# A change to a kernel

A Trainium2 kernel in raw Bass. Each change is traced through the code before it is run; then its result is given, and at the end why.

## The inputs

From the reference program:

~~~python
kernel_name = 'mk_gnn_ffn_d4_gnn_r16_d9afd5'
~~~

The reference program's inputs, by name, type and shape:

~~~text
x: float32 [625, 512]
src: int32 [20000]
dst: int32 [20000]
edge_type_32: int32 [20000]
edge_weight: float32 [20000]
edge_weight1: float32 [20000, 1]
L0_gnn_weight: float32 [8, 512, 512]
L0_gnn_bias: float32 [512]
L0_ffn_Wg: float32 [512, 16]
L0_ffn_bg: float32 [16]
L0_ffn_We: float32 [16, 512, 512]
L0_ffn_be: float32 [16, 512]
L1_gnn_W_conv: float32 [512, 128]
L1_gnn_b_conv: float32 [128]
L1_gnn_W_lin: float32 [128, 512]
L1_gnn_b_lin: float32 [512]
L1_ffn_gate_weight: float32 [1, 512, 8]
L1_ffn_experts: float32 [8, 512, 512]
L2_gnn_bases: float32 [8, 512, 512]
L2_gnn_w_comp: float32 [32, 8]
L2_gnn_h_bias: float32 [512]
L2_ffn_W_ih: float32 [4, 2048, 512]
L2_ffn_W_hh: float32 [4, 2048, 512]
L2_ffn_b_ih: float32 [4, 2048]
L2_ffn_b_hh: float32 [4, 2048]
L2_ffn_W_sel: float32 [4, 1536]
L2_ffn_b_sel: float32 [4]
L3_gnn_W1: float32 [512, 1024]
L3_gnn_att_src1: float32 [4, 256]
L3_gnn_att_dst1: float32 [4, 256]
L3_gnn_b1: float32 [1024]
L3_gnn_W2: float32 [1024, 1024]
L3_gnn_att_src2: float32 [4, 256]
L3_gnn_att_dst2: float32 [4, 256]
L3_gnn_b2: float32 [1024]
L3_gnn_fcW: float32 [1024, 512]
L3_gnn_fcb: float32 [512]
L3_ffn_r_w1: float32 [512, 128]
L3_ffn_r_b1: float32 [128]
L3_ffn_r_w2: float32 [128, 3]
L3_ffn_r_b2: float32 [3]
L3_ffn_wq0: float32 [512, 512]
L3_ffn_wk0: float32 [512, 512]
L3_ffn_wv0: float32 [512, 512]
L3_ffn_wo0: float32 [512, 512]
L3_ffn_wq1: float32 [512, 512]
L3_ffn_wk1: float32 [512, 256]
L3_ffn_wv1: float32 [512, 256]
L3_ffn_wo1: float32 [512, 512]
L3_ffn_wq2: float32 [512, 512]
L3_ffn_wk2: float32 [512, 64]
L3_ffn_wv2: float32 [512, 64]
L3_ffn_wo2: float32 [512, 512]
~~~

## The kernel

This version passes the check below. Parts that the changes do not touch are left out, as marked.

~~~python
from contextlib import ExitStack
import concourse.bass as bass
from concourse import mybir
from concourse.alu_op_type import AluOpType as ALU
F32 = mybir.dt.float32
F16 = mybir.dt.float16
BF16 = mybir.dt.bfloat16
U32 = mybir.dt.uint32
I32 = mybir.dt.int32
ACT = mybir.ActivationFunctionType
X_AXIS = mybir.AxisListType.X
RMAX = bass.bass_isa.ReduceOp.absmax
N = 625
D = 512
R = 125
NT = N // R
KC = D // 128
E = 20000
# ... lines 19 to 25 stand in the diff
def allocate(nc, ctx, I):
    B = Buffers()
    B.I = I
    def sb(name, shape, dt):
        return ctx.enter_context(nc.sbuf_tensor(name, shape, dt))
    def sem(name):
        return ctx.enter_context(nc.semaphore(name))
    B.x = sb("x", [R, NT, D], F32)
    B.xn_full = sb("xn", [128, NT * D], F32)
    B.xn = B.xn_full[0:R, :].rearrange("p (j d) -> p j d", j=NT)
    B.xnT = sb("xnT", [128, KC * N], F32)
    B.ident = sb("ident", [128, 128], F32)
    B.iota_h = sb("iota_h", [R, N], F16)
    B.iota_f = sb("iota_f", [R, N], F32)
    B.ones = sb("ones", [128, 128], F32)
    B.zero = sb("zero", [128, 512], BF16)
    B.srci = sb("srci", [R, ET], I32)
    B.w = sb("w", [R, ET], F32)
    B.srcf = sb("srcf", [R, ET], F32)
    B.dstf = sb("dstf", [R, ET], F32)
    B.cnt = sb("cnt", [R, NT, N], F32)
    B.wdeg = sb("wdeg", [R, NT], F32)
    B.stats = sb("ln_stats_sb", [R, NT, 6], F32)
    B.mv = sb("ln_mv", [R, NT, 2], F32)
    B.var = sb("ln_var_sb", [R, NT], F32)
    B.root = sb("ln_root", [R, NT], F32)
    B.rstd = sb("ln_rstd_sb", [R, NT], F32)
    B.bank = [ctx.enter_context(nc.psum_tensor(f"bank{i}", [128, 512], F32)) for i in range(8)]
    B.ln_stats, B.ln_aggr, B.ln_rstd, B.ln_norm, B.ln_turn, B.ln_xnT, B.ln_var, B.ln_sqrt = [
        sem(n) for n in ("ln_stats", "ln_aggr", "ln_rstd", "ln_norm", "ln_turn", "ln_xnT", "ln_var", "ln_sqrt")]
    B.ln_calls = 0
    return B
def load_constants(nc, B):
    I = B.I
    with ExitStack() as ctx:
        loaded = ctx.enter_context(nc.semaphore("const_loaded"))
# ... lines 62 to 123 left out
def count_edges(nc, ctx, B):
    I = B.I
    def sb(name, shape, dt):
        return here.enter_context(nc.sbuf_tensor(name, shape, dt))
    def sem(name):
        return nc.alloc_semaphore(name)
    (loaded, cast, wsplit, hot_ready, hot_used, wcols, done) = [
        sem("cnt_" + n) for n in "loaded cast wsplit hot_ready hot_used wcols done".split()]
    evac = sem("cnt_evac")
    S = N + 3
    TAIL = S - 512
    with ExitStack() as here:
# ... lines 136 to 180 left out
        def _(pe):
            for i in range(7):
                nc.tensor.matmul(B.bank[i][0:R, :], B.zero[0:R, 0:R], B.zero[0:R, :], start=True, stop=False)
            def add(k, b):
# ... lines 185 to 196 left out
def chebyshev(nc, ctx, B):
    I = B.I
    K = I["L0_gnn_weight"].shape[0]
    def sb(name, shape, dt):
        return here.enter_context(nc.sbuf_tensor(name, shape, dt))
    def sem(name):
        return nc.alloc_semaphore(name)
# ... lines 204 to 207 left out
    w_loaded = (w_loaded0, w_loaded1)
    xnT = B.xnT[:].rearrange("p (c n) -> p c n", c=KC)
    with ExitStack() as here:
        wk = sb("cheb_w", [128, 2, KC, D], F32)
        bias = sb("cheb_bias", [1, D], F32)
# ... lines 213 to 323 left out
def route_expert(nc, ctx, B):
    I = B.I
    EX = I["L0_ffn_Wg"].shape[1]
    def sb(name, shape, dt):
        return here.enter_context(nc.sbuf_tensor(name, shape, dt))
    def sem(name):
        return nc.alloc_semaphore(name)
# ... lines 331 to 334 left out
    xnT = B.xnT[:].rearrange("p (c n) -> p c n", c=KC)
    with ExitStack() as here:
# ... lines 337 to 345 left out
        score = sb("route_score", [1, EX], F32)
        total_e = sb("route_total_e", [1, 1], F32)
        inv = sb("route_inv", [1, 1], F32)
        best = sb("route_best", [1, 8], F32)
        pick = sb("route_pick", [1, 8], U32)
        gate = sb("route_gate", [1, 1], F32)
        gates = sb("route_gates", [R, 1], F32)
# ... lines 353 to 411 left out
SLOTS = 16
LOT = 4
AHEAD = 2
def gcn(nc, ctx, B):
    I = B.I
    H = I["L1_gnn_W_conv"].shape[1]
    def sb(name, shape, dt):
        return here.enter_context(nc.sbuf_tensor(name, shape, dt))
    def sem(name):
        return nc.alloc_semaphore(name)
    (loaded, deg_step, root_done, rsqrt_step, h_done, h_scaled, h_stored, idx_kept, hot_ready,
     hot_used, agg_done, agg_kept, bias_ready, bias_done, out_done) = [sem("gcn_" + n) for n in (
         "loaded deg_step root_done rsqrt_step h_done h_scaled h_stored idx_kept hot_ready "
         "hot_used agg_done agg_kept bias_ready bias_done out_done").split()]
# ... lines 426 to 428 left out
    xnT = B.xnT[:].rearrange("p (c n) -> p c n", c=KC)
    with ExitStack() as here:
# ... lines 431 to 442 left out
        rows = sb("gcn_rows", [R, SLOTS, H], F32)
# ... lines 444 to 467 left out
        def _(dve):
# ... lines 469 to 489 left out
            with dve.Fori(0, ET // SLOTS) as g:
                for i in range(SLOTS):
                    k = g * SLOTS + i
                    dve.wait_ge(hot_used, k + 1)
                    if i % LOT == 0:
                        at = (i + AHEAD * LOT) % SLOTS
# ... lines 496 to 550 left out
def choose_experts(nc, ctx, B):
    I = B.I
    EX = I["L1_ffn_experts"].shape[0]
    ROUNDS = -(-(N // EX) // 8)
    SPARE = 8 * ROUNDS - N // EX
    def sb(name, shape, dt):
        return here.enter_context(nc.sbuf_tensor(name, shape, dt))
    def sem(name):
        return nc.alloc_semaphore(name)
# ... lines 560 to 563 left out
    w_loaded = (w_loaded0, w_loaded1)
    xnT = B.xnT[:].rearrange("p (c n) -> p c n", c=KC)
    with ExitStack() as here:
        wg = sb("choose_wg", [128, KC, EX], F32)
        we = sb("choose_we", [128, 2, KC, D], F32)
        gates = sb("choose_gates", [R, NT, EX], F32)
# ... lines 570 to 577 left out
        order = sb("choose_order", [R, NT, EX], F32)
# ... lines 579 to 687 left out
def relational(nc, ctx, B):
    with nc.sbuf_tensor("rel_largest", [128, L2_BASES + 2], F32) as largest:
        B.largest = largest
        relational_rows(nc, ctx, B)
        relational_sum(nc, ctx, B)
def relational_rows(nc, ctx, B):
    I = B.I
# ... lines 695 to 699 left out
    def sb(name, shape, dt):
        return here.enter_context(nc.sbuf_tensor(name, shape, dt))
    def sem(name):
        return nc.alloc_semaphore(name)
# ... lines 704 to 707 left out
    w_loaded = (w_loaded0, w_loaded1)
# ... lines 709 to 711 left out
    B.rel_h = nc.dram_tensor("rel_h", (N * NR, D), F32, kind="Internal").ap()
    xnT = B.xnT[:].rearrange("p (c n) -> p c n", c=KC)
# ... lines 714 to 834 left out
BUFS = 4
def relational_sum(nc, ctx, B):
    I = B.I
    NR = I["c_w_compT"].shape[1]
    NB = L2_BASES
    def sb(name, shape, dt):
        return here.enter_context(nc.sbuf_tensor(name, shape, dt))
    def sem(name):
        return nc.alloc_semaphore(name)
    (loaded, idx_step, max_step, max_all, scale_step, norm_ready, hi_ready, lo_ready, hot_ready, used, bias_done,
     done) = [sem("sum_" + n) for n in (
         "loaded idx_step max_step max_all scale_step norm_ready hi_ready lo_ready hot_ready used bias_done "
         "done").split()]
    gathered = [sem(f"sum_gathered{i}") for i in range(SLOTS)]
    idx_ready = [sem(f"sum_idx_ready{i}") for i in range(SLOTS // LOT)]
    with ExitStack() as here:
        et = sb("sum_et", [R, ET], I32)
        norm = sb("sum_norm", [R, ET], F32)
        bias = sb("sum_bias", [1, D], F32)
# ... lines 854 to 856 left out
        rows = sb("sum_rows", [R, SLOTS, D], F32)
        parts = sb("sum_parts", [R, BUFS, 2, D], F16)
# ... lines 859 to 865 left out
        scale, inv = bits[0:R, 0:1].bitcast(F32), bits[0:R, 1:2].bitcast(F32)
# ... lines 867 to 886 left out
        def _(dve):
# ... lines 888 to 923 left out
            with dve.Fori(0, ET // SLOTS) as g:
                for i in range(SLOTS):
                    k = dve.snap(g * SLOTS + i)
                    dve.wait_ge(used, k + 1)
                    if i % LOT == 0:
                        at = (i + AHEAD * LOT) % SLOTS
                        nc.vector.tensor_copy(idx[:, at:at + LOT], idx_all[:, bass.ds(k + AHEAD * LOT, LOT)]
                                              ).then_inc(idx_ready[at // LOT], 1)
                    nc.vector.tensor_scalar(hot[:, i % BUFS, :], B.iota_h[:], B.dstf[:, bass.ds(k, 1)], None,
                                            ALU.is_equal).then_inc(hot_ready, 1)
                    dve.wait_ge(hi_ready, k + 1)
                    nc.vector.scalar_tensor_tensor(out=parts[:, i % BUFS, 1, :], in0=rows[:, i, :],
                                                   scalar=norm[:, bass.ds(k, 1)], in1=parts[:, i % BUFS, 0, :],
                                                   op0=ALU.mult, op1=ALU.subtract).then_inc(lo_ready, 1)
            dve.wait_ge(bias_done, 1)
            for m in range(NT):
                nc.vector.tensor_tensor(B.x[:, m, :], B.x[:, m, :], B.bank[NT][0:R, :], ALU.add
                                        ).then_inc(scale_step, 1)
            for m in range(NT):
                dve.wait_ge(scale_step, 8 + m)
                dve.wait_ge(done, m + 1)
                nc.vector.scalar_tensor_tensor(out=B.x[:, m, :], in0=B.bank[m][0:R, :], scalar=inv, in1=B.x[:, m, :],
                                               op0=ALU.mult, op1=ALU.add)
        @block.scalar
        def _(act):
            act.wait_ge(norm_ready, 1)
            with act.Fori(0, ET // SLOTS) as g:
                for i in range(SLOTS):
# ... lines 952 to 957 left out
                    nc.scalar.activation(parts[:, i % BUFS, 0, :], rows[:, i, :], ACT.Copy,
                                         scale=norm[:, bass.ds(k, 1)]).then_inc(hi_ready, 1)
        @block.tensor
        def _(pe):
            pe.wait_ge(loaded, 48)
            nc.tensor.matmul(B.bank[NT][0:R, :], B.ones[0:1, 0:R], bias[:], start=True, stop=True
# ... lines 964 to 967 left out
            with pe.Fori(0, ET // SLOTS) as g:
                for i in range(SLOTS):
                    pe.wait_ge(lo_ready, g * SLOTS + i + 1)
                    pe.wait_ge(hot_ready, g * SLOTS + i + 1)
                    for m in range(NT):
                        for a in range(2):
                            last = nc.tensor.matmul(B.bank[m][0:R, :], hot[:, i % BUFS, m * R:(m + 1) * R],
                                                    parts[:, i % BUFS, a, :], start=False, stop=False)
                    last.then_inc(used, 1)
            for m in range(NT):
                nc.tensor.matmul(B.bank[m][0:R, :], B.zero[0:R, 0:R], B.zero[0:R, :], start=False, stop=True
                                 ).then_inc(done, 1)
# ... lines 980 to 1080 stand in the diff
                                            stop=(c == KC - 1))
            last.then_inc(lx_done, 1)
BLOCKS = CELLS * KC * 4
SHIFT = 2
def lstm(nc, ctx, B):
    lstm_inputs(nc, ctx, B)
    with ExitStack() as here:
        def sb(name, shape, dt):
            return here.enter_context(nc.sbuf_tensor("lstm_" + name, shape, dt))
# ... lines 1090 to 1095 stand in the diff
        split_weights(nc, ctx, B, L)
        lstm_steps(nc, ctx, B, L)
        add_hidden(nc, ctx, B, L)
def split_weights(nc, ctx, B, L):
    I = B.I
    def sb(name, shape, dt):
        return here.enter_context(nc.sbuf_tensor("split_" + name, shape, dt))
    def sem(name):
        return nc.alloc_semaphore("split_" + name)
    (s_loaded, max_step, max_all, scale_step, scale_ready, hi_ready, lo_ready) = [sem(n) for n in (
        "s_loaded max_step max_all scale_step scale_ready hi_ready lo_ready").split()]
    w_loaded = [sem(f"w_loaded{s}") for s in range(CELLS)]
    PER = BLOCKS // CELLS
    parts = L.raw[:].bitcast(F16).rearrange("p n (a k) -> p n a k", a=2)
    with ExitStack() as here:
        mx = sb("mx", [128, CELLS], F32)
# ... lines 1112 to 1117 left out
        scale = bits[:, 0:1].bitcast(F32)
        @block.sync
        def _(sp):
            for s in range(CELLS):
                sp.dma_start(L.raw[:, SHIFT + s * PER:SHIFT + (s + 1) * PER, :], I["c_w_hh"][s]
                             ).then_inc(w_loaded[s], 16)
            sp.dma_start(L.lx, B.lx.rearrange("(a t) s -> a (t s)", a=1)).then_inc(s_loaded, 16)
            sp.dma_start(L.wsel[:], I["c_w_sel_state"]).then_inc(s_loaded, 16)
            sp.wait_ge(s_loaded, 32)
        @block.vector
        def _(dve):
            for s in range(CELLS):
                dve.wait_ge(w_loaded[s], 16)
                nc.vector.tensor_reduce(mx[:, s:s + 1], L.raw[:, SHIFT + s * PER:SHIFT + (s + 1) * PER, :].rearrange(
                    "p n k -> p (n k)"), X_AXIS, ALU.max, apply_absolute_value=True).then_inc(max_step, 1)
            dve.wait_ge(max_step, CELLS)
            nc.vector.tensor_reduce(mx1[:], mx[:], X_AXIS, ALU.max).then_inc(max_step, 1)
            dve.wait_ge(max_all, 1)
            nc.vector.tensor_scalar(expo[:], mxa[:].bitcast(I32), 23, None, ALU.logical_shift_right
                                    ).then_inc(scale_step, 1)
            dve.wait_ge(scale_step, 1)
            nc.vector.tensor_scalar(expo[:], expo[:], 32, None, ALU.max).then_inc(scale_step, 1)
            dve.wait_ge(scale_step, 2)
            nc.vector.tensor_scalar(code[:, 0:1], expo[:], -1.0, 268.0, ALU.mult, ALU.add).then_inc(scale_step, 1)
            nc.vector.tensor_scalar(code[:, 1:2], expo[:], -24.0, None, ALU.add).then_inc(scale_step, 1)
            dve.wait_ge(scale_step, 4)
# ... lines 1144 to 1149 stand in the diff
                                               in1=parts[:, n, 0, :], op0=ALU.mult, op1=ALU.subtract
                                               ).then_inc(lo_ready, 1)
        @block.gpsimd
        def _(pool):
            pool.wait_ge(max_step, CELLS + 1)
            nc.gpsimd.partition_all_reduce(mxa[:], mx1[:], 128, RMAX).then_inc(max_all, 1)
        @block.scalar
        def _(act):
            act.wait_ge(scale_ready, 1)
            for n in range(BLOCKS):
                if n >= SHIFT:
                    act.wait_ge(lo_ready, n - SHIFT + 1)
# ... lines 1162 to 1215 stand in the diff
                pool.wait_ge(h_ready, n)
                nc.gpsimd.tensor_copy(L.h[:, bass.ds(t * 4, 4)], state[:, 4:8]).then_inc(h_kept, 1)
            keep(0, 1)
            with pool.Fori(1, STEPS) as t:
                keep(t, t + 1)
# ... lines 1221 to 1235 stand in the diff
            with act.Fori(1, STEPS - 1) as t:
                activate(act.snap(t + 1))
            activate(STEPS, ahead=False)
        @block.tensor
        def _(pe):
# ... lines 1241 to 1256 stand in the diff
                last.then_inc(score_done, 1)
                keep_clock_up(WARM_PICK - 1)
                pe.wait_ge(init, 1)
                pe.wait_ge(h_lo_ready, t)
                keep_clock_up(1)
                pe.wait_ge(init, 1)
# ... lines 1263 to 1278 stand in the diff
                    with pe.Else():
                        cell(1)
                with pe.Else():
                    with pe.If(s < 3):
# ... lines 1283 to 1308 stand in the diff
                dve.wait_ge(ig_ready, n)
                nc.vector.tensor_tensor(state[:, 0:4], fc[:], ig[:], ALU.add).then_inc(c_ready, 1)
            def weigh_h(n):
                dve.wait_ge(sig_o, n)
                nc.vector.tensor_tensor(h_weight[:], L.wsel[:, :, 4:8], act_out[:, 12:16].rearrange(
                    "p (a k) -> p a k", a=1).to_broadcast((128, CELLS, KC)), ALU.mult).then_inc(h_weight_ready, 1)
            def new_h(n):
                dve.wait_ge(tc_ready, n)
                nc.vector.scalar_tensor_tensor(out=state[:, 4:8], in0=act_out[:, 12:16], scalar=H_SCALE, in1=tc[:],
                                               op0=ALU.mult, op1=ALU.mult).then_inc(h_ready, 1)
                dve.wait_ge(h_ready, n)
                nc.vector.tensor_copy(h_parts[:, :, 0], state[:, 4:8]).then_inc(h_hi_ready, 1)
                dve.wait_ge(h_hi_ready, n)
                nc.vector.tensor_tensor(h_parts[:, :, 1], state[:, 4:8], h_parts[:, :, 0], ALU.subtract
                                        ).then_inc(h_lo_ready, 1)
            def choose(t):
                dve.wait_ge(init, 1)
                dve.wait_ge(score_done, t)
                nc.vector.max(top[:], score).then_inc(top_ready, 1)
                dve.wait_ge(init, 1)
                dve.wait_ge(top_ready, t)
# ... lines 1330 to 1370 stand in the diff
    with nc.Block() as block:
        @block.tensor
        def _(pe):
            for m in range(NT):
                for c in range(KC):
                    last = nc.tensor.transpose(B.bank[m][0:R, c * 128:(c + 1) * 128], h[:, m * R:(m + 1) * R, c],
                                               B.ident[:])
                last.then_inc(turned, 1)
        @block.vector
        def _(dve):
            for m in range(NT):
                dve.wait_ge(turned, m + 1)
                for c in range(KC):
                    x = B.x[:, m, :].rearrange("p (q c r) -> p q c r", q=4, c=KC)[:, :, c, :]
                    nc.vector.scalar_tensor_tensor(
                        out=x, in0=B.bank[m][0:R, c * 128:(c + 1) * 128].rearrange("p (q r) -> p q r", q=4),
                        scalar=1.0 / H_SCALE, in1=x, op0=ALU.mult, op1=ALU.add)
HEADS = 4
HID = 256
HH = HEADS * HID
def graph_attention(nc, ctx, B):
    I = B.I
    with ExitStack() as here:
        def sb(name, shape, dt):
            return here.enter_context(nc.sbuf_tensor(name, shape, dt))
# ... lines 1396 to 1402 left out
        xnT = B.xnT[:].rearrange("p (c n) -> p c n", c=KC)
        gat_layer(nc, ctx, B, G, 1, xnT, KC)
# ... lines 1405 to 1408 left out
def add_self_loops(nc, ctx, B, G):
    loaded, looped = [nc.alloc_semaphore("loops_" + n) for n in ("loaded", "looped")]
# ... lines 1411 to 1423 left out
def gat_layer(nc, ctx, B, G, layer, inT, kc):
    I = B.I
    def sb(name, shape, dt):
        return here.enter_context(nc.sbuf_tensor(f"gat{layer}_" + name, shape, dt))
    def sem(name):
        return nc.alloc_semaphore(f"gat{layer}_" + name)
# ... lines 1430 to 1433 left out
    with ExitStack() as here:
        w = sb("w", [128, kc, HH], F32)
        att = sb("att", [R, 2, HH], F32)
        bias = sb("bias", [R, HH], F32)
# ... lines 1438 to 1448 left out
        inv = sb("inv", [R, 4], F32)
        res = sb("res", [R, 2, HID], F32)
        block = here.enter_context(nc.Block())
        TILES = [(hd, m) for hd in range(HEADS) for m in range(NT)]
# ... lines 1453 to 1562 left out
        def _(dve):
# ... lines 1564 to 1600 left out
            def finish(i):
                hd, m = TILES[i]
                s = slice(i % 4, i % 4 + 1)
                dve.wait_ge(p_ready, i + 1)
                nc.vector.tensor_scalar(total[:, s], total[:, s], 1e-16, None, ALU.add).then_inc(step, 1)
                dve.wait_ge(step, 2 * NT + 2 * i + 1)
                nc.vector.reciprocal(inv[:, s], total[:, s]).then_inc(step, 1)
                dve.wait_ge(step, 2 * NT + 2 * i + 2)
                dve.wait_ge(out_done, i + 1)
                if i >= 2:
                    dve.wait_ge(kept, i - 1)
                nc.vector.scalar_tensor_tensor(out=res[:, i % 2, :], in0=B.bank[6 + i % 2][0:R, 0:HID],
                                               scalar=inv[:, s], in1=bias[:, hd * HID:(hd + 1) * HID],
                                               op0=ALU.mult, op1=ALU.add).then_inc(scaled, 1)
# ... lines 1615 to 1634 left out
def gat_turn(nc, ctx, B, G, layer):
    turned, kept_a, kept_v = [nc.alloc_semaphore(f"gat_turn{layer}_{n}")
# ... lines 1637 to 1660 left out
def gat_head(nc, ctx, B, G):
    I = B.I
    loaded, done = [nc.alloc_semaphore("fc_" + n) for n in ("loaded", "done")]
    C = HH // 128
    with ExitStack() as here:
        w = here.enter_context(nc.sbuf_tensor("fc_w", [128, C, D], F32))
        bias = here.enter_context(nc.sbuf_tensor("fc_bias", [1, D], F32))
# ... lines 1668 to 1686 left out
AH = 8
DK = D // AH
KV = (8, 4, 1)
def routed_attention(nc, ctx, B):
    I = B.I
    NK = len(KV)
    def sb(name, shape, dt):
        return here.enter_context(nc.sbuf_tensor("att_" + name, shape, dt))
    def sem(name):
        return nc.alloc_semaphore("att_" + name)
# ... lines 1697 to 1702 left out
    STAGES = 3
    w_loaded = [sem(f"w_loaded{i}") for i in range(STAGES)]
    xnT = B.xnT[:].rearrange("p (c n) -> p c n", c=KC)
    PAIRS = [(w, i) for w in "qkvo" for i in range(NK)]
    TILES = [(hd, m) for hd in range(AH) for m in range(NT)]
    M = len(TILES)
    with ExitStack() as here:
# ... lines 1710 to 1719 left out
        score = sb("score", [1, 8], F32)
        best = sb("best", [1, 8], F32)
        pick = sb("pick", [1, 8], U32)
# ... lines 1723 to 1735 left out
        inv = sb("inv", [R, 2], F32)
# ... lines 1737 to 1842 left out
        def _(act):
# ... lines 1844 to 1851 left out
            def expo(i):
# ... lines 1853 to 1857 left out
                nc.scalar.activation(p[:, i % 2, 0:500], B.bank[b][0:R, 0:500], ACT.Exp, bias=nmx[:, i % 2:i % 2 + 1],
                                     scale=DK ** -0.5, accum_out=s2[:, i % 2, 0:1])
                nc.scalar.activation(p[:, i % 2, 500:N], B.bank[b + 1][0:R, 0:R], ACT.Exp,
                                     bias=nmx[:, i % 2:i % 2 + 1], scale=DK ** -0.5, accum_out=s2[:, i % 2, 1:2]
# ... lines 1862 to 1882 left out
        def _(pe):
# ... lines 1884 to 1895 left out
            for n in range(2 * KC):
# ... lines 1897 to 1902 left out
                for c in range(KC):
                    wt = wmix[:, which, c, c2 * 128:(c2 + 1) * 128]
# ... lines 1905 to 1967 left out
def store(nc, ctx, B, out):
    stored = nc.alloc_semaphore("out_stored")
    with nc.Block() as block:
        @block.sync
        def _(sp):
            sp.dma_start(out.rearrange("(j p) d -> p j d", p=R), B.x[:]).then_inc(stored, 16)
            sp.wait_ge(stored, 16)
def program(nc, I, out):
    with ExitStack() as ctx:
        B = allocate(nc, ctx, I)
        load_constants(nc, B)
        for stage in (count_edges, chebyshev, route_expert, gcn, choose_experts, relational, lstm, graph_attention,
                      routed_attention):
            if stage is not count_edges:
                layernorm(nc, B)
            with nc.cleanup_on_exit():
                stage(nc, ctx, B)
        store(nc, ctx, B, out)
def lay_out(inputs):
    import numpy as np
    out = {k: np.ascontiguousarray(v) for k, v in inputs.items()}
    out["c_ident"] = np.eye(128, dtype=np.float32)
# ... lines 1990 to 2004 stand in the diff
    out["c_w_sel_state"] = np.ascontiguousarray(np.concatenate([c, h], 2))
    out["c_w_sel_x"] = np.ascontiguousarray(w[:, 1024:].reshape(4, 4, 128).transpose(2, 1, 0))
    return out
def kernel(**inputs):
    import numpy as _np
    import concourse.bacc as _bacc
    from concourse import mybir as _mybir
    from concourse.bass_utils import run_bass_kernel_spmd as _run
    nc = _bacc.Bacc("TRN2", target_bir_lowering=False, num_devices=1)
    arrays, aps = {}, {}
    for name, a in lay_out(inputs).items():
        arrays[f"in_{name}"] = a
        aps[name] = nc.dram_tensor(f"in_{name}", a.shape, _mybir.dt.from_np(a.dtype), kind="ExternalInput").ap()
    out = nc.dram_tensor("out_0", (625, 512), _mybir.dt.from_np(_np.dtype("float32")), kind="ExternalOutput").ap()
# ... lines 2019 to 2021 left out
~~~

## The check

Each version is built for the chip and then run in the instruction-level simulator with its race detector on. The run must end, and the outputs must be finite and agree with the reference within bounds. A version can fail by a data race, a semaphore race, a deadlock, NaN or inf, wrong values, a read of memory that it has not written, or a refusal by the build. The simulator fills memory that was never written with NaN and refuses most reads of bytes that still belong to an earlier tile.

## Change 1, to the kernel above

~~~diff
--- before.py
+++ after.py
@@ -19,7 +19,7 @@
 ET = E // R
 EPS = 1e-5
 BIG = 1e30
-WARM_PICK, WARM_GATES = 4, 4
+WARM_PICK = 4
 H_SCALE = 1024.0
 class Buffers:
     pass
@@ -980,101 +980,118 @@
 STEPS = N
 CELLS = 4
 GC = D // 128 * 4
-CHUNK = 25
-RING = 3 * CHUNK
+GATES = 4
+XG_CHUNK = 5
+XG_SLOTS = 3
+XG_RING = XG_SLOTS * XG_CHUNK
+XG_ROWS = GATES * 4 * 3
 def lstm_inputs(nc, ctx, B):
     I = B.I
     def sb(name, shape, dt):
         return here.enter_context(nc.sbuf_tensor("xg_" + name, shape, dt))
     def sem(name):
         return nc.alloc_semaphore("xg_" + name)
-    (b_loaded, bias_ready, done, kept_a, kept_v, lx_done, lx_kept, lx_stored) = [sem(n) for n in (
-        "b_loaded bias_ready done kept_a kept_v lx_done lx_kept lx_stored").split()]
+    (b_loaded, bias_ready, done, value_ready, hi_ready, rest_ready, mid_ready, lo_ready, lx_done, lx_kept,
+     lx_stored) = [sem(n) for n in (
+         "b_loaded bias_ready done value_ready hi_ready rest_ready mid_ready lo_ready lx_done lx_kept "
+         "lx_stored").split()]
     w_loaded = [sem(f"w_loaded{i}") for i in range(2)]
-    stored = [sem(f"stored{i}") for i in range(2)]
-    B.xg = nc.dram_tensor("lstm_xg", (CELLS, 128, STEPS * GC), F32, kind="Internal").ap()
+    stored = [sem(f"stored{i}") for i in range(4)]
+    GROUPS = GATES * 4
+    TILES = GROUPS * NT
+    B.xg = nc.dram_tensor("lstm_xg", (GROUPS, 3, STEPS, 512), BF16, kind="Internal").ap()
     B.lx = nc.dram_tensor("lstm_lx", (STEPS, CELLS), F32, kind="Internal").ap()
     xnT = B.xnT[:].rearrange("p (c n) -> p c n", c=KC)
-    CUT = 313
-    LOADS = 2 * CELLS
     with ExitStack() as here:
-        w = sb("w", [128, 2, KC, GC // 2, 128], F32)
-        b_ih = sb("b_ih", [128, CELLS * GC], F32)
-        b_hh = sb("b_hh", [128, CELLS * GC], F32)
+        w = sb("w", [128, 2, KC, 512], F32)
+        b_ih = sb("b_ih", [R, GROUPS, 512], F32)
+        b_hh = sb("b_hh", [R, GROUPS, 512], F32)
         ws = sb("ws", [128, KC, CELLS], F32)
         bs = sb("bs", [1, CELLS], F32)
-        g = sb("g", [128, 2, STEPS, GC], F32)
+        value = sb("value", [R, 4, 512], F32)
+        parts = sb("parts", [R, 4, 3, 512], BF16)
         lx = sb("lx_sb", [R, NT, CELLS], F32)
         block = here.enter_context(nc.Block())
         @block.sync
         def _(sp):
-            sp.dma_start(b_ih[:], I["c_b_ih"]).then_inc(b_loaded, 16)
-            sp.dma_start(b_hh[:], I["c_b_hh"]).then_inc(b_loaded, 16)
+            sp.dma_start(w[:, 0], I["c_w_ih"][0]).then_inc(w_loaded[0], 16)
+            sp.dma_start(b_ih[:].rearrange("p g d -> p (g d)"), I["c_b_ih"].rearrange("(a d) -> a d", a=1).to_broadcast((R, 8192))).then_inc(b_loaded, 16)
+            sp.dma_start(b_hh[:].rearrange("p g d -> p (g d)"), I["c_b_hh"].rearrange("(a d) -> a d", a=1).to_broadcast((R, 8192))).then_inc(b_loaded, 16)
             sp.dma_start(ws[:], I["c_w_sel_x"]).then_inc(b_loaded, 16)
             sp.dma_start(bs[:], I["L2_ffn_b_sel"].rearrange("(a s) -> a s", a=1)).then_inc(b_loaded, 16)
-            for n in range(LOADS):
+            for n in range(1, GROUPS):
                 if n >= 2:
-                    sp.wait_ge(done, GC // 2 * (n - 1))
-                sp.dma_start(w[:, n % 2], I["c_w_ih"][n // 2, :, :, n % 2]).then_inc(w_loaded[n % 2], 16)
+                    sp.wait_ge(done, NT * (n - 1))
+                sp.dma_start(w[:, n % 2], I["c_w_ih"][n]).then_inc(w_loaded[n % 2], 16)
             sp.wait_ge(lx_kept, 1)
             sp.dma_start(B.lx.rearrange("(j p) s -> p j s", p=R), lx[:]).then_inc(lx_stored, 16)
             sp.wait_ge(lx_stored, 16)
         @block.gpsimd
         def _(pool):
-            for s in range(CELLS):
-                pool.wait_ge(kept_a, GC * (s + 1))
-                pool.wait_ge(kept_v, GC * (s + 1))
-                pool.dma_start(B.xg[s], g[:, s % 2].rearrange("p t g -> p (t g)")).then_inc(stored[s % 2], 16)
-            for i in range(2):
-                pool.wait_ge(stored[i], 16 * (CELLS // 2))
+            for i in range(TILES):
+                n, m = i // NT, i % NT
+                pool.wait_ge(lo_ready, i + 1)
+                pool.dma_start(B.xg[n, :, m * R:(m + 1) * R, :].rearrange("a t g -> t a g"), parts[:, i % 4]
+                               ).then_inc(stored[i % 4], 16)
+            for k in range(4):
+                pool.wait_ge(stored[k], 16 * (TILES // 4))
         @block.vector
         def _(dve):
+            def take(i):
+                dve.wait_ge(done, i + 1)
+                nc.vector.tensor_tensor(value[:, i % 4], B.bank[i % 6][0:R, :], b_ih[:, i // NT], ALU.add
+                                        ).then_inc(value_ready, 1)
+            def take_rest(i):
+                dve.wait_ge(hi_ready, i + 1)
+                nc.vector.tensor_tensor(value[:, i % 4], value[:, i % 4], parts[:, i % 4, 0], ALU.subtract
+                                        ).then_inc(rest_ready, 1)
+            def take_lo(i):
+                dve.wait_ge(mid_ready, i + 1)
+                nc.vector.tensor_tensor(parts[:, i % 4, 2], value[:, i % 4], parts[:, i % 4, 1], ALU.subtract
+                                        ).then_inc(lo_ready, 1)
             dve.wait_ge(b_loaded, 64)
             nc.vector.tensor_tensor(b_ih[:], b_ih[:], b_hh[:], ALU.add).then_inc(bias_ready, 1)
             dve.wait_ge(bias_ready, 1)
-            for s in range(CELLS):
-                if s >= 2:
-                    dve.wait_ge(stored[s % 2], 16 * (s // 2))
-                for c in range(GC):
-                    i = s * GC + c
-                    dve.wait_ge(done, i + 1)
-                    nc.vector.tensor_scalar(g[:, s % 2, CUT:STEPS, c], B.bank[2 * (i % 4) + 1][:, 0:STEPS - CUT],
-                                            b_ih[:, i:i + 1], None, ALU.add).then_inc(kept_v, 1)
+            for i in range(TILES + 2):
+                if i < TILES:
+                    take(i)
+                if 1 <= i <= TILES:
+                    take_rest(i - 1)
+                if i >= 2:
+                    take_lo(i - 2)
             dve.wait_ge(lx_done, 1)
-            nc.vector.tensor_copy(lx[:], B.bank[0][0:R, 0:NT * CELLS].rearrange("p (j s) -> p j s", j=NT)
+            nc.vector.tensor_copy(lx[:], B.bank[7][0:R, 0:NT * CELLS].rearrange("p (j s) -> p j s", j=NT)
                                   ).then_inc(lx_kept, 1)
         @block.scalar
         def _(act):
-            act.wait_ge(bias_ready, 1)
-            for s in range(CELLS):
-                if s >= 2:
-                    act.wait_ge(stored[s % 2], 16 * (s // 2))
-                for c in range(GC):
-                    i = s * GC + c
-                    act.wait_ge(done, i + 1)
-                    nc.scalar.activation(g[:, s % 2, 0:CUT, c], B.bank[2 * (i % 4)][:, 0:CUT], ACT.Identity,
-                                         bias=b_ih[:, i:i + 1]).then_inc(kept_a, 1)
+            def keep_hi(i):
+                if i >= 4:
+                    act.wait_ge(stored[i % 4], 16 * (i // 4))
+                act.wait_ge(value_ready, i + 1)
+                nc.scalar.copy(parts[:, i % 4, 0], value[:, i % 4]).then_inc(hi_ready, 1)
+            def keep_mid(i):
+                act.wait_ge(rest_ready, i + 1)
+                nc.scalar.copy(parts[:, i % 4, 1], value[:, i % 4]).then_inc(mid_ready, 1)
+            for i in range(TILES + 1):
+                if i < TILES:
+                    keep_hi(i)
+                if i >= 1:
+                    keep_mid(i - 1)
         @block.tensor
         def _(pe):
-            for i in range(CELLS * GC):
-                n = i // (GC // 2)
-                if i % (GC // 2) == 0:
+            for i in range(TILES):
+                n, m = i // NT, i % NT
+                if m == 0:
                     pe.wait_ge(w_loaded[n % 2], 16 * (n // 2 + 1))
-                if i >= 4:
-                    pe.wait_ge(kept_a, i - 3)
-                    pe.wait_ge(kept_v, i - 3)
+                if i >= 6:
+                    pe.wait_ge(value_ready, i - 5)
                 for c in range(KC):
-                    wt = w[:, n % 2, c, i % (GC // 2), :]
-                    nc.tensor.matmul(B.bank[2 * (i % 4)][:, 0:CUT], wt, xnT[:, c, 0:CUT], start=(c == 0),
-                                     stop=(c == KC - 1))
-                    last = nc.tensor.matmul(B.bank[2 * (i % 4) + 1][:, 0:N - CUT], wt, xnT[:, c, CUT:N],
+                    last = nc.tensor.matmul(B.bank[i % 6][0:R, :], xnT[:, c, m * R:(m + 1) * R], w[:, n % 2, c, :],
                                             start=(c == 0), stop=(c == KC - 1))
                 last.then_inc(done, 1)
             pe.wait_ge(b_loaded, 64)
-            pe.wait_ge(kept_a, CELLS * GC)
-            pe.wait_ge(kept_v, CELLS * GC)
-            for m in range(NT):
-                o = B.bank[0][0:R, m * CELLS:(m + 1) * CELLS]
+            for m in range(NT):
+                o = B.bank[7][0:R, m * CELLS:(m + 1) * CELLS]
                 nc.tensor.matmul(o, B.ones[0:1, 0:R], bs[:], start=True, stop=False)
                 for c in range(KC):
                     last = nc.tensor.matmul(o, xnT[:, c, m * R:(m + 1) * R], ws[:, c, :], start=False,
@@ -1090,6 +1107,7 @@
         L = Buffers()
         L.raw = sb("w", [128, BLOCKS + SHIFT, 512], F32)
         L.inv = sb("inv_scale", [128, 1], F32)
+        L.up = sb("up_scale", [128, 1], F32)
         L.wsel = sb("wsel", [128, CELLS, 8], F32)
         L.lx = B.xn_full[0:1, 0:STEPS * CELLS]
         L.h = B.xnT
@@ -1144,6 +1162,7 @@
             nc.vector.tensor_scalar(bits[:], code[:], 23, None, ALU.logical_shift_left).then_inc(scale_ready, 1)
             dve.wait_ge(scale_ready, 1)
             nc.vector.tensor_copy(L.inv[:], bits[:, 1:2].bitcast(F32)).then_inc(scale_step, 1)
+            nc.vector.tensor_scalar(L.up[:], scale, H_SCALE, None, ALU.mult).then_inc(scale_step, 1)
             for n in range(BLOCKS):
                 dve.wait_ge(hi_ready, n + 1)
                 nc.vector.scalar_tensor_tensor(out=parts[:, n, 1, :], in0=L.raw[:, n + SHIFT, :], scalar=scale,
@@ -1162,54 +1181,59 @@
                 nc.scalar.activation(parts[:, n, 0, :], L.raw[:, n + SHIFT, :], ACT.Copy, scale=scale
                                      ).then_inc(hi_ready, 1)
 def lstm_steps(nc, ctx, B, L):
+    I = B.I
     def sb(name, shape, dt):
         return here.enter_context(nc.sbuf_tensor("step_" + name, shape, dt))
     def sem(name):
         return nc.alloc_semaphore("step_" + name)
-    (init, xg_loaded, input_score_ready, score_done, top_ready, picked, xgs_ready, done_f, done_ig, done_o, summed_f,
-     summed_ig, summed_o, gates_f, gates_ig, gates_o, sig_f, sig_i, tanh_g, sig_o, fc_ready, ig_ready, c_ready,
-     tc_ready, h_weight_ready, h_ready, h_hi_ready, h_lo_ready, h_kept) = [sem(n) for n in (
-         "init xg_loaded input_score_ready score_done top_ready picked xgs_ready done_f done_ig done_o summed_f "
-         "summed_ig summed_o gates_f gates_ig gates_o sig_f sig_i tanh_g sig_o fc_ready ig_ready c_ready "
-         "tc_ready h_weight_ready h_ready h_hi_ready h_lo_ready h_kept").split()]
+    (init, cleared, rows_loaded, rows_ready, xg_loaded, injected, input_score_ready, score_done, top_ready, picked,
+     done_f, done_g, done_i, done_o, summed_f, summed_g, summed_i, summed_o, sig_f, sig_i, tanh_g, sig_o, fc_ready,
+     ig_ready, c_ready, tc_ready, h_weight_ready, h_ready, h_hi_ready, h_lo_ready, h_kept) = [sem(n) for n in (
+         "init cleared rows_loaded rows_ready xg_loaded injected input_score_ready score_done top_ready picked "
+         "done_f done_g done_i done_o summed_f summed_g summed_i summed_o sig_f sig_i tanh_g sig_o fc_ready "
+         "ig_ready c_ready tc_ready h_weight_ready h_ready h_hi_ready h_lo_ready h_kept").split()]
     w = L.raw[:, 0:BLOCKS, :].bitcast(F16).rearrange("p (s c q) (a k) -> p s c q a k", s=CELLS, c=KC, a=2)
-    part_f = (0, 4, B.bank[0], done_f, summed_f, gates_f)
-    part_ig = (4, 12, B.bank[1], done_ig, summed_ig, gates_ig)
-    part_o = (12, 16, B.bank[2], done_o, summed_o, gates_o)
-    parts = (part_f, part_ig, part_o)
-    score = B.bank[3][0:1, 0:8]
-    idle = B.bank[4]
+    part_f = (0, B.bank[0], done_f, summed_f)
+    part_g = (1, B.bank[1], done_g, summed_g)
+    part_i = (2, B.bank[2], done_i, summed_i)
+    part_o = (3, B.bank[3], done_o, summed_o)
+    parts = (part_f, part_g, part_i, part_o)
+    score = B.bank[4][0:1, 0:8]
+    idle = B.bank[5]
+    halves = [(c, a) for c in range(KC) for a in range(2)]
     with ExitStack() as here:
-        xg = sb("xg", [128, CELLS, RING * GC], F32)
-        xgs = sb("xgs", [128, GC], F32)
+        xg = sb("xg", [128, XG_RING * 512], BF16)
+        rows_f = sb("rows_f", [128, GATES, 128], F32)
+        rows = sb("rows", [128, GATES, 128], BF16)
         state = sb("state", [128, 8], F32)
         h_parts = sb("h_parts", [128, KC, 32], F16)
         input_score = sb("input_score", [1, CELLS], F32)
         top = sb("top", [1, 8], F32)
         pick = sb("pick", [1, 8], U32)
         summed = sb("summed", [128, GC], F32)
-        gates = sb("gates", [128, GC], F32)
         act_out = sb("act_out", [128, GC], F32)
         tc = sb("tc", [128, 4], F32)
         h_weight = sb("h_weight", [128, CELLS, KC], F32)
         fc = sb("fc", [128, 4], F32)
         ig = sb("ig", [128, 4], F32)
         block = here.enter_context(nc.Block())
+        xg_rows = B.xg.rearrange("n a t g -> (n a) (t g)")
+        BLOCK = XG_CHUNK * 512
         @block.sync
         def _(sp):
-            for k in range(3):
-                sp.dma_start(xg[:, :, k * CHUNK * GC:(k + 1) * CHUNK * GC],
-                             B.xg[:, :, k * CHUNK * GC:(k + 1) * CHUNK * GC].rearrange("s p g -> p s g")
+            sp.dma_start(rows_f[:], I["c_xg_rows"]).then_inc(rows_loaded, 16)
+            sp.wait_ge(cleared, 1)
+            for k in range(XG_SLOTS):
+                sp.dma_start(xg[0:XG_ROWS, k * BLOCK:(k + 1) * BLOCK], xg_rows[:, k * BLOCK:(k + 1) * BLOCK]
                              ).then_inc(xg_loaded, 16)
                 sp.wait_ge(xg_loaded, 16 * (k + 1))
-            with sp.Fori(3, STEPS // CHUNK) as k:
+            with sp.Fori(XG_SLOTS, STEPS // XG_CHUNK) as k:
                 sp.wait_ge(init, 1)
                 sp.wait_ge(xg_loaded, k * 16)
-                sp.wait_ge(xgs_ready, (k - 2) * CHUNK)
-                sp.dma_start(xg[:, :, bass.ds((k % 3) * (CHUNK * GC), CHUNK * GC)],
-                             B.xg[:, :, bass.ds(k * (CHUNK * GC), CHUNK * GC)].rearrange("s p g -> p s g")
+                sp.wait_ge(injected, (k - (XG_SLOTS - 1)) * XG_CHUNK - 1)
+                sp.dma_start(xg[0:XG_ROWS, bass.ds((k % XG_SLOTS) * BLOCK, BLOCK)], xg_rows[:, bass.ds(k * BLOCK, BLOCK)]
                              ).then_inc(xg_loaded, 16)
-            sp.wait_ge(xg_loaded, STEPS // CHUNK * 16)
+            sp.wait_ge(xg_loaded, STEPS // XG_CHUNK * 16)
         @block.gpsimd
         def _(pool):
             def keep(t, n):
@@ -1221,15 +1245,20 @@
         @block.scalar
         def _(act):
             def activate(n, ahead=True):
-                act.wait_ge(gates_f, n)
-                nc.scalar.activation(act_out[:, 0:4], gates[:, 0:4], ACT.Sigmoid).then_inc(sig_f, 1)
-                act.wait_ge(gates_ig, n)
-                nc.scalar.activation(act_out[:, 4:8], gates[:, 4:8], ACT.Sigmoid).then_inc(sig_i, 1)
-                nc.scalar.activation(act_out[:, 8:12], gates[:, 8:12], ACT.Tanh).then_inc(tanh_g, 1)
+                act.wait_ge(summed_f, n)
+                nc.scalar.activation(act_out[:, 0:4], summed[:, 0:4], ACT.Sigmoid, scale=L.inv[:, 0:1]
+                                     ).then_inc(sig_f, 1)
+                act.wait_ge(summed_g, n)
+                nc.scalar.activation(act_out[:, 4:8], summed[:, 4:8], ACT.Tanh, scale=L.inv[:, 0:1]
+                                     ).then_inc(tanh_g, 1)
+                act.wait_ge(summed_i, n)
+                nc.scalar.activation(act_out[:, 8:12], summed[:, 8:12], ACT.Sigmoid, scale=L.inv[:, 0:1]
+                                     ).then_inc(sig_i, 1)
                 if ahead:
                     nc.scalar.copy(input_score[:], L.lx[:, bass.ds(n * CELLS, CELLS)]).then_inc(input_score_ready, 1)
-                act.wait_ge(gates_o, n)
-                nc.scalar.activation(act_out[:, 12:16], gates[:, 12:16], ACT.Sigmoid).then_inc(sig_o, 1)
+                act.wait_ge(summed_o, n)
+                nc.scalar.activation(act_out[:, 12:16], summed[:, 12:16], ACT.Sigmoid, scale=L.inv[:, 0:1]
+                                     ).then_inc(sig_o, 1)
                 act.wait_ge(c_ready, n)
                 nc.scalar.activation(tc[:], state[:, 0:4], ACT.Tanh).then_inc(tc_ready, 1)
             activate(1)
@@ -1241,16 +1270,36 @@
             def keep_clock_up(products):
                 for _ in range(products):
                     nc.tensor.matmul(idle[:], w[:, 0, 0, 0, 0, 0:128], w[:, 0, 0, 0, 0, :], start=True, stop=True)
+            def inject(part, at):
+                p, bank, _, _ = part
+                return nc.tensor.matmul(bank[:], rows[:, p, :], xg[:, at], start=True, stop=False)
+            def add_half(part, s, c, a, stop):
+                p, bank, _, _ = part
+                for q in range(4):
+                    last = nc.tensor.matmul(bank[32 * q:32 * q + 32, 128 * s:128 * s + 128], h_parts[:, c, :],
+                                            w[:, s, c, q, a, 128 * p:128 * p + 128], start=False, stop=stop,
+                                            tile_position=(0, 32 * q))
+                return last
             pe.wait_ge(init, 1)
+            pe.wait_ge(rows_ready, 1)
+            pe.wait_ge(xg_loaded, 16)
+            for part in parts:
+                inject(part, slice(0, 512)).then_inc(part[2], 1)
             with pe.Fori(1, STEPS) as t:
+                pe.wait_ge(xg_loaded, (t // XG_CHUNK + 1) * 16)
+                at = bass.ds((t % XG_RING) * 512, 512)
+                for part in parts:
+                    pe.wait_ge(part[3], t)
+                    last = inject(part, at)
+                last.then_inc(injected, 1)
                 pe.wait_ge(init, 1)
                 pe.wait_ge(input_score_ready, t)
                 nc.tensor.matmul(score[:, 0:CELLS], B.ones[0:1, 0:1], input_score[:], start=True, stop=False)
                 pe.wait_ge(c_ready, t)
                 for k in range(KC):
                     nc.tensor.matmul(score[:, 0:CELLS], state[:, k:k + 1], L.wsel[:, :, k], start=False, stop=False)
+                pe.wait_ge(tc_ready, t)
                 pe.wait_ge(h_weight_ready, t)
-                pe.wait_ge(tc_ready, t)
                 for k in range(KC):
                     last = nc.tensor.matmul(score[:, 0:CELLS], tc[:, k:k + 1], h_weight[:, :, k], start=False,
                                             stop=(k == KC - 1))
@@ -1263,16 +1312,10 @@
                 pe.wait_ge(picked, t)
                 s = pe.value_load(pick[0:1, 0:1])
                 def cell(s):
-                    for first, end, bank, done, _, _ in parts:
-                        for c in range(KC):
-                            for a in range(2):
-                                for q in range(4):
-                                    last = nc.tensor.matmul(
-                                        bank[32 * q:32 * q + 32, 0:32 * (end - first)], h_parts[:, c, :],
-                                        w[:, s, c, q, a, 32 * first:32 * end],
-                                        start=(c == 0 and a == 0), stop=(c == KC - 1 and a == 1),
-                                        tile_position=(0, 32 * q))
-                        last.then_inc(done, 1)
+                    for part in parts:
+                        for c, a in halves:
+                            last = add_half(part, s, c, a, stop=(c == KC - 1 and a == 1))
+                        last.then_inc(part[2], 1)
                 with pe.If(s < 2):
                     with pe.If(s < 1):
                         cell(0)
@@ -1283,26 +1326,19 @@
                         cell(2)
                     with pe.Else():
                         cell(3)
-                keep_clock_up(WARM_GATES)
         @block.vector
         def _(dve):
-            def add_rows(part, t):
-                first, end, bank, done, summed_part, _ = part
-                dve.wait_ge(done, t)
-                nc.vector.tensor_reduce(summed[:, first:end], bank[:, 0:32 * (end - first)].rearrange(
+            def add_rows(part, s, n):
+                p, bank, done, summed_part = part
+                dve.wait_ge(done, n)
+                nc.vector.tensor_reduce(summed[:, 4 * p:4 * p + 4], bank[:, bass.ds(s * 128, 128)].rearrange(
                     "p (b r) -> p b r", r=32), X_AXIS, ALU.add, apply_transpose=True).then_inc(summed_part, 1)
-            def add_input(part, t):
-                first, end, _, _, summed_part, gates_part = part
-                dve.wait_ge(summed_part, t)
-                nc.vector.scalar_tensor_tensor(out=gates[:, first:end], in0=summed[:, first:end],
-                                               scalar=L.inv[:, 0:1], in1=xgs[:, first:end], op0=ALU.mult,
-                                               op1=ALU.add).then_inc(gates_part, 1)
             def forget(n):
                 dve.wait_ge(sig_f, n)
                 nc.vector.tensor_tensor(fc[:], act_out[:, 0:4], state[:, 0:4], ALU.mult).then_inc(fc_ready, 1)
             def new_i(n):
+                dve.wait_ge(tanh_g, n)
                 dve.wait_ge(sig_i, n)
-                dve.wait_ge(tanh_g, n)
                 nc.vector.tensor_tensor(ig[:], act_out[:, 4:8], act_out[:, 8:12], ALU.mult).then_inc(ig_ready, 1)
             def new_c(n):
                 dve.wait_ge(fc_ready, n)
@@ -1330,41 +1366,30 @@
                 nc.vector.max_index(pick[:], top[:], score).then_inc(picked, 1)
                 dve.wait_ge(init, 1)
                 dve.wait_ge(picked, t)
-                s = dve.value_load(pick[0:1, 0:1], min_val=0, max_val=CELLS - 1)
-                dve.wait_ge(xg_loaded, (t // CHUNK + 1) * 16)
-                nc.vector.tensor_copy(xgs[:], xg[:, bass.ds(s, 1), bass.ds((t % RING) * GC, GC)]
-                                      ).then_inc(xgs_ready, 1)
-            def finish(t, n):
-                add_rows(part_f, t)
-                dve.wait_ge(xgs_ready, t)
-                add_input(part_f, t)
-                add_rows(part_ig, t)
+                return dve.value_load(pick[0:1, 0:1], min_val=0, max_val=CELLS - 1)
+            def finish(s, t, n):
+                add_rows(part_f, s, n)
+                add_rows(part_g, s, n)
                 forget(n)
-                add_input(part_ig, t)
-                add_rows(part_o, t)
+                add_rows(part_i, s, n)
+                add_rows(part_o, s, n)
                 new_i(n)
-                add_input(part_o, t)
-                dve.wait_ge(h_kept, t)
+                if t is not None:
+                    dve.wait_ge(h_kept, t)
                 new_c(n)
                 weigh_h(n)
                 new_h(n)
+            nc.vector.memset(xg[:], 0.0).then_inc(cleared, 1)
             nc.vector.memset(score, -3e38)
             nc.vector.memset(state[:], 0.0)
             nc.vector.memset(h_parts[:], 0.0).then_inc(init, 1)
             dve.wait_ge(init, 1)
-            dve.wait_ge(xg_loaded, 16)
-            for first, end, _, _, _, gates_part in parts:
-                nc.vector.tensor_copy(gates[:, first:end], xg[:, 0, first:end]).then_inc(gates_part, 1)
-            forget(1)
-            new_i(1)
-            new_c(1)
-            weigh_h(1)
-            new_h(1)
-            choose(1)
-            with dve.Fori(1, STEPS - 1) as t:
-                finish(t, t + 1)
-                choose(t + 1)
-            finish(STEPS - 1, STEPS)
+            dve.wait_ge(rows_loaded, 16)
+            nc.vector.tensor_scalar(rows[:], rows_f[:], L.up[:, 0:1], None, ALU.mult).then_inc(rows_ready, 1)
+            finish(0, None, 1)
+            with dve.Fori(1, STEPS) as t:
+                s = choose(t)
+                finish(s, t, t + 1)
 def add_hidden(nc, ctx, B, L):
     turned = nc.alloc_semaphore("hidden_turned")
     h = L.h[:].rearrange("p (t c) -> p t c", c=KC)
@@ -1990,15 +2015,18 @@
     out["c_w_compT"] = np.ascontiguousarray(out.pop("L2_gnn_w_comp").T)
     out["c_same16"] = np.tile(np.eye(16, dtype=np.float32), (8, 1))
     out["c_sel4"] = np.kron(np.eye(4, dtype=np.float32), np.ones((1, 125), np.float32))
-    order = [1, 0, 2, 3]
+    order = [1, 2, 0, 3]
     w = out.pop("L2_ffn_W_ih").reshape(4, 4, 4, 4, 32, 4, 128)[:, order]
-    w = w.transpose(0, 6, 5, 1, 3, 2, 4).reshape(4, 128, 4, 2, 8, 128)
-    out["c_w_ih"] = np.ascontiguousarray(w)
+    out["c_w_ih"] = np.ascontiguousarray(w.transpose(1, 2, 6, 5, 0, 3, 4).reshape(16, 128, 4, 512))
     w = out.pop("L2_ffn_W_hh").reshape(4, 4, 4, 4, 32, 4, 4, 32)[:, order]
     out["c_w_hh"] = np.ascontiguousarray(w.transpose(0, 5, 7, 6, 2, 1, 3, 4).reshape(4, 128, 16, 512))
     for name in ("b_ih", "b_hh"):
         b = out.pop("L2_ffn_" + name).reshape(4, 4, 4, 4, 32)[:, order]
-        out["c_" + name] = np.ascontiguousarray(b.transpose(2, 4, 0, 1, 3).reshape(128, 64))
+        out["c_" + name] = np.ascontiguousarray(b.transpose(1, 2, 0, 3, 4).reshape(8192))
+    rows = np.zeros((128, 4, 128), np.float32)
+    for n in range(16):
+        rows[3 * n:3 * n + 3, n // 4, 32 * (n % 4)] = 1.0
+    out["c_xg_rows"] = rows
     w = out.pop("L2_ffn_W_sel")
     h, c = (w[:, i * 512:(i + 1) * 512].reshape(4, 4, 4, 32).transpose(1, 3, 0, 2).reshape(128, 4, 4)
             for i in range(2))
~~~

### Trace

1. Hunks in order.
- `WARM_GATES` goes; `WARM_PICK = 4` stays.
- `lstm_inputs`: DRAM `xg` becomes (16, 3, 625, 512) BF16. Tiles `value` and `parts` have four slots, banks 0..5 rotate, and bank 7 holds lx. New semaphores are `value_ready`, `hi_ready`, `rest_ready`, `mid_ready`, `lo_ready` and `stored[2..3]`.
- `lstm` adds `L.up`; `split_weights` writes it.
- `lstm_steps`: SBUF `xg` is [128, 7680] BF16, `rows_f` and `rows` are new, and `xgs` and `gates` go. Banks 0..3 are f, g, i, o; score moves to bank 4 and idle to bank 5.
- Sync, scalar, tensor and vector programs follow: `inject`, `add_half`, `finish(s, t, n)`.
- `lay_out`: order [1, 2, 0, 3], new weight and bias layouts, `c_xg_rows`.

2. Names and counts. The first tuple holds 11 names for 11 strings; the step tuple holds 31 for 31, in the same order. The printed uses of `CHUNK`, `RING`, `CUT` and `WARM_GATES` are all removed.

3. Does `lstm_inputs` fit? `w` 16384 + two biases 65536 + `value` 8192 + `parts` 12288 + about 160 gives 102560 bytes, over roughly 51.6 KB of lasting tiles. It is far below 208 KiB, and `L.raw` is allocated only afterwards. In the steps, `xg` 15360 + `rows_f` 2048 + `rows` 1024 = 18432 replaces 19200 + 128. That shrinks.

4. Weight ring. `w[:, 0]` takes group 0 and n=1 takes slot 1. At n=2 SP waits `done >= 5`, the last tile of group 0. At n=15 it waits 70, the end of group 13. PE asks for `16 * (n // 2 + 1)`: 16 for n=0 and 1, 128 for n=15. Each slot semaphore has one transfer in flight.

5. Banks. PE at i=6 waits `value_ready >= 1`, so bank 0 was read by `take(0)`; at i=79 it waits 74, tile 73, and 79 and 73 share bank 1. lx uses bank 7, untouched by the ring, so removing the final kept waits loses nothing. Its five groups are sequential and on disjoint columns, so a later start flag clears only bits of finished groups.

6. Can the four `value` and `parts` slots be overwritten early? `take(4)` writes value slot 0 after DVE issued `take_lo(0)` in iteration 2. `take_lo(0)` waited `mid_ready >= 1`, so ACT's read is complete, and DVE's own read comes earlier in its FIFO. `take_rest(i)` waits `hi_ready`, which ACT raises after `value_ready`, covering both the RAW and ACT's read. `take_lo(i)` waits `mid_ready`, which follows `rest_ready`. `keep_hi(4)` waits `stored[0] >= 16`; its completion leads through `hi_ready`, `rest_ready` and `mid_ready` to the other two parts. The ring is ordered.

7. Does that pipeline block? Tile 0's `hi` is issued in ACT iteration 0 and `mid` in iteration 1; `take_lo(0)` is in DVE iteration 2; ACT needs `stored[0]` only in iteration 4. Pool waits `lo_ready i+1` in order. The final values are 16·20 for 80 tiles. No cycle.

8. Layout. Weights are transposed to (gate, q, k, kc, s, b, r): n = gate·4 + q, column = s·128 + b·32 + r. Bias is (gate, q, s, b, r), matching `b_ih[:, i // NT]`. The recurrent weights give columns gate·128 + b·32 + r with q selecting the output rows 32q, and `add_half` puts them at 128s. `rows[3n:3n+3, n // 4, 32 * (n % 4)]` sends the three parts to row 32q of gate n//4. DRAM rows `(n a)` are 3n+a, the same indices. Part 1 is g, part 2 is i, and ACT applies Tanh to 4:8 and Sigmoid to 8:12.

9. Scale. Exponent codes are 268-e and e-24, so scale·inv = 2^(268-e-127+e-24-127) = 2^-10. `L.up` = scale·1024 then gives up·inv = 1. A power of two is exact in BF16, and three BF16 parts carry the fp32 value. `L.up` is written after `scale_ready`; lines 1112 to 1117, declaring `bits`, are left out save what is printed.

10. First reads. Partitions 48..127 of `xg` meet zero weights but are read all the same; `memset(xg[:], 0.0)` covers all 128 and raises `cleared`, which SP awaits before loading 0:48. PE waits `init`, `rows_ready` and `xg_loaded >= 16`. `rows_f` is awaited by `rows_loaded >= 16`. Operands are legal: BF16 by BF16, 512 output columns, one bank.

11. `xg` ring in the steps. The prologue waits after each load: 16, 32, 48. At k=3 SP waits `injected >= 4`: steps 1..4 plus the uncounted step 0, so chunk 0 is consumed. At k=124 it waits 609, the last step of chunk 121. PE at t=5 waits 32, and at t=624 waits 2000. PE can reach injected=14 with chunks 0..2 loaded, so SP moves at 4. The matmuls complete in order, so one increment on `part_o` covers four reads.

12. Bank reuse in the loop. At t=1 `inject` waits `summed_f >= 1`, `summed_g`, `summed_i` and `summed_o`, all produced by `finish(0, None, 1)` from the prologue's `done = 1`. Cell at t raises `done` to t+1, which `add_rows(..., n=t+1)` awaits. At t=624 this gives 625, matching ACT's last `activate(STEPS)`.

13. Accumulation. The Trainium skill's PSUM page says a start matmul clears its bank × quadrants and sets the bits it writes. `inject` writes all 512 columns and 128 rows, so every later `start=False` half adds. One group is open per bank. Other rows get zeros, so the 32-row transpose reduction holds row 32q (input plus hi) and 32q+1 (lo).

14. Is a read without a stop a fault? Step 0 reads bank columns 0:128 after `inject` with `stop=False`. The same page says the last flag has no observable effect and a synchronised read of a partial sum is allowed. Semantically this is sound; a stricter check in the builder or simulator would be the open risk.

15. WAR on the small tiles. `add_rows` n+1 rewrites `summed[0:4]` after DVE awaited `sig_f n`; g and i are covered by `new_i`, o by `weigh_h`. ACT rewrites `act_out` only after `summed_* n+1`, later in DVE order than all reads of n. `input_score` is rewritten after `summed_i n`, which follows `score_done n-1`. `state[4:8]` waits `h_kept t`; for n=1 there is no earlier reader. `h_parts` is rewritten after `done_o n`, when PE has finished.

16. Score and pick. Bank 4 is memset before `init`; `choose(t)` runs 1..624 as PE does. PE's next score matmul waits `input_score_ready t+1`, which follows `max_index` at t. `s` has bounds 0..3, so `ds(s * 128, 128)` stays in the bank. The swapped order of the `tc_ready` and `h_weight_ready` waits leaves both before the product.

17. Weighing. Every ring, count and layout closed. The riskiest new access is `inject` overwriting a whole bank before the choice is known; `pe.wait_ge(part[3], t)` closes it. The residue is the unstopped group of step 14 and the dynamic PSUM slice under `apply_transpose`. The forecast is a pass.

Verdict before the run: it passes the check (chance of passing: 79 in 100).

### Result

The version failed with a data race.

~~~text
RaceCondition: Single-core race (core 0)
WRITE(xg_value) without proper synchronization with prior op READ(xg_value) which is DVE instruction #1574, but this WRITE is only synchronized with DVE instructions through #1573.
Prior Instruction I-4729 : DVE TensorTensor wait:S[xg_mid_ready]>=1 out=[dt.bfloat16@xg_parts_set+1024:[[6144, 125], [1, 512]]] in=[dt.float32@xg_value_set:[[2048, 125], [1, 512]], dt.bfloat16@xg_parts_set+512:[[6144, 125], [1, 512]]] op=AluOpType.subtract  update:S[xg_lo_ready]++1
Current Instruction I-4737 : DVE TensorTensor wait:S[xg_done]>=5 out=[dt.float32@xg_value_set:[[2048, 125], [1, 512]]] in=[dt.float32@bank4_set:[[512, 125], [1, 512]], dt.float32@xg_b_ih_set:[[8192, 125], [1, 512]]] op=AluOpType.add  update:S[xg_value_ready]++1
~~~

## Why change 1 failed

Another version passed the same check. Against the failing version:

~~~diff
--- before.py
+++ after.py
@@ -1038,6 +1038,8 @@
         @block.vector
         def _(dve):
             def take(i):
+                if i >= 4:
+                    dve.wait_ge(lo_ready, i - 3)
                 dve.wait_ge(done, i + 1)
                 nc.vector.tensor_tensor(value[:, i % 4], B.bank[i % 6][0:R, :], b_ih[:, i // NT], ALU.add
                                         ).then_inc(value_ready, 1)
@@ -1270,9 +1272,9 @@
             def keep_clock_up(products):
                 for _ in range(products):
                     nc.tensor.matmul(idle[:], w[:, 0, 0, 0, 0, 0:128], w[:, 0, 0, 0, 0, :], start=True, stop=True)
-            def inject(part, at):
+            def inject(part, at, stop):
                 p, bank, _, _ = part
-                return nc.tensor.matmul(bank[:], rows[:, p, :], xg[:, at], start=True, stop=False)
+                return nc.tensor.matmul(bank[:], rows[:, p, :], xg[:, at], start=True, stop=stop)
             def add_half(part, s, c, a, stop):
                 p, bank, _, _ = part
                 for q in range(4):
@@ -1284,13 +1286,13 @@
             pe.wait_ge(rows_ready, 1)
             pe.wait_ge(xg_loaded, 16)
             for part in parts:
-                inject(part, slice(0, 512)).then_inc(part[2], 1)
+                inject(part, slice(0, 512), stop=True).then_inc(part[2], 1)
             with pe.Fori(1, STEPS) as t:
                 pe.wait_ge(xg_loaded, (t // XG_CHUNK + 1) * 16)
                 at = bass.ds((t % XG_RING) * 512, 512)
                 for part in parts:
                     pe.wait_ge(part[3], t)
-                    last = inject(part, at)
+                    last = inject(part, at, stop=False)
                 last.then_inc(injected, 1)
                 pe.wait_ge(init, 1)
                 pe.wait_ge(input_score_ready, t)
~~~

`take(4)` writes `value[:, 0]`, since 4 % 4 = 0, and `take_lo(0)` still reads that slot. DVE issues `take(2)`, `take_rest(1)`, `take_lo(0)`, `take(3)`, `take_rest(2)`, `take_lo(1)`, then `take(4)`. Only a wait or an explicit drain counts as order here, and the message shows it missing: the write is "only synchronized with DVE instructions through #1573", and the read is #1574.

The number fits the chain. `take_lo(1)` waits `mid_ready >= 2`; ACT's `keep_mid(1)` waited `rest_ready >= 2`, raised by `take_rest(1)`, the instruction just before `take_lo(0)`. Nothing DVE had awaited shows `lo_ready >= 1`. The wait on `done >= 5` does not either, because PE tile 4 waits for no `value_ready`.

Hunk 1 adds `dve.wait_ge(lo_ready, i - 3)`: 1 at i=4, 76 at i=79, exactly the completion of `take_lo(i - 4)`. It supplies the missing order rather than hiding the pair.

On a chip harm is unlikely. The skill pages call VectorE's queue strict FIFO, and three DVE instructions stand between read and write. Their measured same-engine hazard is a read after a write, cleared by one intervening op. No chip run shows this pair.

The trace in hindsight. Step 6 went wrong. It asked the right question and closed it with "DVE's own read comes earlier in its FIFO", after "`take_lo(0)` waited `mid_ready >= 1`, so ACT's read is complete". The second clause settles ACT's read; the first takes issue order for completion order.

The printed code showed the gap: the only wait in `take` is `dve.wait_ge(done, i + 1)`, and only Pool waits on `lo_ready`. Following the waits back from `take(4)` reaches `take_rest(1)` and stops one instruction short. The same code waits on DVE's own semaphores elsewhere, as in `dve.wait_ge(h_ready, n)`. Step 7's iteration order was right: it puts `take_lo(0)` in DVE iteration 2, and the printed loop puts `take(4)` in iteration 4.

Step 17's "Every ring, count and layout closed" falls with step 6. Step 14's doubt about the unstopped group in the prologue was left open, and this run stopped earlier, so it is not run. The recounted byte sums, ring waits and bank numbers of the other steps hold.

To carry over. When a change adds a slot ring that one engine both reads and later rewrites, find the wait that proves the old slot's last reader complete, including a reader on the writing engine itself. A wait on an earlier stage of the same tile proves only what came before that reader.
